# A change to a kernel

A Trainium2 kernel in Tile. Each change is traced through the code before it is run; then its result is given, and at the end why.

## The inputs

From the reference program:

~~~python
kernel_name = 'mk_conv_preact_d2_conv_nchw512_769f76'
~~~

The reference program's inputs, by name, type and shape:

~~~text
x: float32 [2, 512, 64, 64]
L0_conv_dw_w: float32 [512, 1, 3, 3]
L0_conv_dw_b: float32 [512]
L0_conv_ln_g: float32 [512]
L0_conv_ln_b: float32 [512]
L0_conv_off_w: float32 [512, 288]
L0_conv_off_b: float32 [288]
L0_conv_mask_w: float32 [512, 144]
L0_conv_mask_b: float32 [144]
L0_conv_in_w: float32 [512, 512]
L0_conv_in_b: float32 [512]
L0_conv_out_w: float32 [512, 512]
L0_conv_out_b: float32 [512]
L1_conv_Wq: float32 [64, 512]
L1_conv_Wk: float32 [64, 512]
L1_conv_Wv: float32 [512, 512]
L1_conv_align_w: float32 [64]
L1_conv_Wfc: float32 [512, 512]
L1_conv_bfc: float32 [512]
L1_conv_gamma: float32 [512]
L1_conv_beta: float32 [512]
~~~

## The kernel

This version passes the check below. Parts that the changes do not touch are left out, as marked.

~~~python
from collections import deque
from contextlib import ExitStack
from itertools import zip_longest
import concourse.bass as bass
import concourse.tile as tile
from concourse import mybir
from concourse.masks import make_identity
from concourse._compat import with_exitstack
F32 = mybir.dt.float32
I32 = mybir.dt.int32
AF = mybir.ActivationFunctionType
ALU = mybir.AluOpType
# ... lines 13 to 24 left out
G = 16
# ... lines 26 to 39 left out
def general_path(ctx: ExitStack, tc: tile.TileContext, t_in: dict, out: bass.AP):
# ... lines 41 to 78 left out
    with ExitStack() as l0:
# ... lines 80 to 83 left out
        sm = l0.enter_context(tc.tile_pool(name="l0small", bufs=2))
# ... lines 85 to 107 left out
        def build_table(n):
            for kb in range(KB):
                raw = []
                st = sm.tile([P, 8, 6], F32, name="gn_st")
                for h in range(2):
# ... lines 113 to 116 left out
                    raw.append(t)
# ... lines 118 to 236 left out
        urgent, lazy = deque(), deque()
        def step(queue):
            while queue:
                try:
                    next(queue[0])
                    return
                except StopIteration:
                    queue.popleft()
        def drain(queue):
            while queue:
                step(queue)
        lazy.append(build_table(0))
# ... lines 249 to 251 left out
        for n in range(NB):
            for t in range(NT):
# ... lines 254 to 258 left out
                if sub == 1 and ch + 1 < NCH:
                    urgent.append(features(n, ch + 1))
                if t == NT - 6 and n + 1 < NB:
                    drain(urgent)
                    lazy.append(build_table(n + 1))
                if t + 1 < NT:
                    urgent.append(sampling(n, t + 1))
                idx, wt = points.pop((n, t))
                acc = sm.tile([P, G, CG], F32, name="acc")
                for g in range(G):
# ... lines 269 to 279 left out
                    step(urgent)
                    step(lazy)
# ... lines 282 to 305 left out
    with ExitStack() as l1:
# ... lines 307 to 312 left out
        with ExitStack() as at:
            aw = at.enter_context(tc.tile_pool(name="l1w", bufs=1))
            kv = at.enter_context(tc.tile_pool(name="l1kv", bufs=1))
            wk2 = at.enter_context(tc.tile_pool(name="l1work", bufs=2))
            ps = at.enter_context(tc.tile_pool(name="l1ps", bufs=2, space=PSUM))
# ... lines 318 to 337 left out
            for n in range(NB):
# ... lines 339 to 346 left out
                for ch in range(NCH):
# ... lines 348 to 354 left out
                    xs.append(xt)
# ... lines 356 to 394 left out
                for qb in range(NCH):
# ... lines 396 to 436 left out
                    else:
                        last.append(ct)
# ... lines 439 to 467 left out
PR, PC = 4, 8
# ... lines 469 to 472 left out
NW = 25
NSEQ = NB * NCH
# ... lines 475 to 477 left out
LEAD = 4
SCORE_MAX = 6.0
@with_exitstack
def kernel_body(ctx: ExitStack, tc: tile.TileContext, t_in: dict, out: bass.AP):
    nc = tc.nc
    keep = ctx.enter_context(tc.tile_pool(name="keep", bufs=1))
    far = keep.tile([P, NSEQ], F32, name="far")
    sums = keep.tile([P, 2, 4 * G], F32, name="sums")
    nc.vector.memset(sums, 0.0)
# ... lines 487 to 491 left out
    again = window_path(tc, t_in, out, far, sums, al, beyond)
# ... lines 493 to 495 left out
def window_path(
    ctx: ExitStack, tc: tile.TileContext, t_in: dict, out: bass.AP, far: bass.AP, sums: bass.AP, al_max: bass.AP,
    beyond: bass.AP,
):
# ... lines 500 to 507 left out
    q_d = [[dram.tile([DQ, 2, CH], F32, name=f"wq{n}_{k}") for k in range(NCH // 2)] for n in range(NB)]
    v_d = [[dram.tile([7, P, 7, P], F32, name=f"wv{n}_{g}") for g in range(NG)] for n in range(NB)]
# ... lines 510 to 548 left out
    def group_norm(mv, k, small, psum):
        result = []
        for _ in group_norm_steps(mv, k, small, psum, result):
            pass
        return result
    with ExitStack() as l0:
# ... lines 555 to 557 left out
        sm = l0.enter_context(tc.tile_pool(name="w0small", bufs=1))
# ... lines 559 to 591 left out
        wf = [io.tile([P, C], F32, tag="res", name="wf", bufs=4) for _ in range(KB)]
# ... lines 593 to 615 left out
        def image_stats(n):
            mv = sm.tile([P, KB, 2], F32, name="gn_mv")
            room = [early[:, 0], early[:, 1], io.tile([P, CH], F32, name="xraw")] if n else []
            pieces, ahead = deque((kb, h) for kb in range(KB) for h in range(NCH)), deque()
            def refill():
                while len(ahead) < 3 and pieces:
                    k2, h2 = pieces.popleft()
                    ahead.append(room[len(pieces) % 3])
# ... lines 624 to 627 left out
            for kb in range(KB):
                st = sm.tile([P, NCH, 6], F32, name="gn_st")
                for h in range(NCH):
                    if n == 0:
                        t = img[kb][:, h * CH : (h + 1) * CH]
                    else:
                        refill()
                        t = ahead.popleft()
# ... lines 636 to 645 left out
        def project(i):
# ... lines 647 to 650 left out
            raws = deque()
            def read(kb):
                if i < 3:
                    raws.append(img[kb][:, lo * W : hi * W].rearrange("p (r c) -> p r c", c=W))
                else:
                    t = io.tile([P, ROWS + 2, W], F32, name="raw", bufs=3)
                    nc.sync.dma_start(t[:, : hi - lo, :].rearrange("p r c -> p (r c)"), x_v[n, :, kb, lo * W : hi * W])
                    raws.append(t[:, : hi - lo, :])
# ... lines 659 to 665 left out
            for kb in range(KB):
                nc.scalar.activation(
                    xn[:, kb, r0 : r0 + hi - lo, :], raws.popleft(),
# ... lines 669 to 751 left out
        def weights(i):
# ... lines 753 to 786 left out
            nc.vector.tensor_add(sums[:, 0], sums[:, 0], sx)
            nc.vector.tensor_add(sums[:, 1], sums[:, 1], rs)
# ... lines 789 to 806 left out
            at = sm.tile([P, G, 4, 32], F32, tag="tx", name="at")
            for b in range(4):
                part = slice(4 * b, 4 * b + 4)
                nc.scalar.copy(
                    at.rearrange("p g t w -> p w t g")[:, :NW, :, part],
# ... lines 812 to 814 left out
            for b in range(4):
                pt = ps.tile([P, 4, P], F32, tag="mm", name="p_tr")
                for g in range(4):
                    nc.tensor.transpose(pt[:, g, :], at[:, 4 * b + g].rearrange("p t w -> p (t w)"), ident)
# ... lines 819 to 831 left out
        def sample(i):
            n, ch = divmod(i, NCH)
            at = [awT[32 * t : 32 * t + NW].rearrange("w g (c s r p) -> w c r g s p", c=2, s=2, r=PR) for t in range(4)]
            for d0 in range(0, PR * PC, 4):
                pb = ps.tile([P, 4, 2 * PX * G], F32, tag="big", bufs=2, name="pb")
                for k in (0, 2, 1, 3):
                    r, c = divmod(d0 + k, PC)
                    off, t = SEL0 - (r * SX + c), c // 2
                    nc.tensor.matmul(
                        pb[:SN, k, :], sel[32 * t : 32 * t + NW, off : off + SN], at[t][:, c % 2, r], start=True, stop=True
# ... lines 842 to 883 left out
        def run(*generators):
            for gen in generators:
                for _ in gen:
                    pass
        class Chain:
            def __init__(self, stage, i):
                self.steps = stage(i) if 0 <= i < NSEQ else iter(())
            def __call__(self, steps=1):
                for _ in range(steps):
                    next(self.steps, None)
            def rest(self):
                for _ in self.steps:
# ... lines 896 to 952 left out
        def next_to_last(y, v, m, w):
# ... lines 954 to 960 left out
            for _ in range(4):
# ... lines 962 to 970 left out
        def last_period(y, v, m, _):
# ... lines 972 to 978 left out
            for _ in range(8):
                m()
                next(norm, None)
            for _ in norm:
# ... lines 983 to 1005 left out
        later, y, f = image_stats(1), Chain(sample, NSEQ), Chain(features, 2)
        def more():
            next(later, None)
        with tc.manual_schedule():
# ... lines 1010 to 1033 left out
            for _ in range(6):
# ... lines 1035 to 1043 left out
            for _ in range(3):
# ... lines 1045 to 1054 left out
            for _ in range(3):
# ... lines 1056 to 1067 left out
            for i in range(NSEQ):
                if i == NCH - 3:
                    run(later)
# ... lines 1071 to 1083 left out
    with ExitStack() as l1, tc.manual_schedule():
# ... lines 1085 to 1096 left out
        def ring_piece(name):
            taken.append(name)
            return piece(name)
        waiting = deque((n, qb, h) for h in range(2) for n in reversed(range(NB)) for qb in range(NCH))
        ready, free, stored = deque(), deque(), deque()
# ... lines 1102 to 1116 left out
        behind = deque()
        def store(queue):
            n, qb, h, ct = behind.popleft()
            queue.dma_start(out_v[n, :, 2 * h : 2 * h + 2, qb * CH : (qb + 1) * CH], ct)
        def put_out(late=False, queue=nc.scalar):
            n, qb, h, ct, xr = ready.popleft()
# ... lines 1123 to 1128 left out
            while behind:
                store(queue)
            nc.vector.tensor_add(ct, ct, xr)
            if late:
                behind.append((n, qb, h, ct))
            else:
                nc.gpsimd.dma_start(out_v[n, :, 2 * h : 2 * h + 2, qb * CH : (qb + 1) * CH], ct)
            free.append(xr)
            stored.append(ct)
            if len(stored) > 3:
                free.append(stored.popleft())
        def refill(queue):
            while waiting and len(free) > 1:
                fetch(lambda name: free.popleft(), queue)
        def fetch(new, queue):
            n, qb, h = waiting.popleft()
            xr = new("xr")
            queue.dma_start(xr, x1_d[n][qb][:, 2 * h : 2 * h + 2, :])
            ct = None
            if n + 1 < NB or qb < NCH - 2:
                ct = new("cr")
                queue.dma_start(ct, c_d[n][qb][:, 2 * h : 2 * h + 2, :])
            ready.append((n, qb, h, ct, xr))
        with ExitStack() as inner:
            wk = inner.enter_context(tc.tile_pool(name="w1work", bufs=1))
            ps = inner.enter_context(tc.tile_pool(name="w1ps", bufs=1, space=PSUM))
            def bank(name):
                return ps.tile([P, 4, HQ], F32, tag="A", name=name, bufs=4)
            def pair_bank(name):
                return bank(name).rearrange("p (a s) q -> p a (s q)", a=2)
            class Bank:
                def tile(self, shape, dtype, tag, name):
                    return pair_bank(name)[:, 0, :]
            ones = bnp.tile([P, P], F32, name="ones_k")
            nc.vector.memset(ones, 1.0)
            def normalize(t, k0, sc, bi):
                for r in range(2):
                    k = k0 + r
                    nc.scalar.activation(
                        t[:, r, :], t[:, r, :], AF.Identity, bias=bi[:, k : k + 1], scale=sc[:, k : k + 1]
                    )
            def load_chunk(n, ch, queue, name="xt"):
                halves = [piece(name) for _ in range(2)]
                for h in range(2):
                    queue.dma_start(halves[h], x1_d[n][ch][:, 2 * h : 2 * h + 2, :])
                return halves
            def load_pixels(n, i, queue):
                return [load_chunk(n, 2 * i + h, queue) for h in range(2)]
            def sum_pixels(engine, pair):
                (a_lo, a_hi), (b_lo, b_hi) = pair
                s = [piece("xs") for _ in range(4)]
                engine.tensor_add(s[0], b_lo, b_hi)
                engine.tensor_sub(s[1], s[0], a_lo)
                engine.tensor_sub(s[2], a_lo, b_lo)
                engine.tensor_sub(s[3], a_hi, s[1])
                return s
            def value_output(queue):
                t = [piece("wc") for _ in range(2)]
                for j in range(2):
                    queue.dma_start(t[j], wc_d[:, 2 * j : 2 * j + 2, :])
                return t
            def sum_value_output(wc):
                b = [x.rearrange("p r (l c) -> p l r c", l=2) for x in wc]
                t = [piece("wcs", (P, 2, 2, HC)) for _ in range(2)]
                nc.vector.tensor_sub(t[0][:, 0], b[0][:, 1], b[0][:, 0])
                nc.vector.tensor_sub(t[0][:, 1], b[1][:, 1], t[0][:, 0])
                nc.vector.tensor_sub(t[1][:, 0], b[1][:, 1], b[0][:, 1])
                nc.vector.tensor_sub(t[1][:, 1], t[0][:, 1], b[1][:, 0])
                return t
            def filling(even, odd, store, room=None):
                def finish(x, at, k):
                    if room:
                        o = room("vsum", (P, 2, 3, P))[:, :k]
                    else:
                        o = wk.tile([P, 2, 3, P], F32, tag="tt", name="vsum", bufs=LEAD + 1)[:, :k]
                    nc.vector.tensor_sub(o[:, :, 0, :], x[:, :, 0, :], x[:, :, 1, :])
                    nc.vector.tensor_add(
                        o[:, :, 1:3, :], o[:, :, 0, :].unsqueeze(2).to_broadcast([P, k, 2, P]), x[:, :, 2:4, :]
                    )
                    to = store[at : at + k].rearrange("j p b m -> p j b m")
                    nc.sync.dma_start(to[:, :, 0:4, :], x)
                    nc.sync.dma_start(to[:, :, 4:7, :], o)
# ... lines 1211 to 1224 stand in the diff
                nc.vector.tensor_sub(odd, odd, mid.to_broadcast([P, 2, 4, P]))
                yield
                finish(odd, 5, 2)
            def key_tile():
                return lent.tile([P, NCH // 2, CH], F32, tag="keys", name="keys")
            def query_tile():
                return lent.tile([P, 2, CH], F32, tag="q", name="q")
            keys = key_tile()
            def load_queries(n, k):
                q = query_tile()
                for h in range(2):
                    nc.gpsimd.dma_start(q[h * DQ : (h + 1) * DQ], q_d[n][k])
                return q
            class Chunk:
                def __init__(self, n, k):
                    self.n, self.k = n, k
# ... lines 1241 to 1246 stand in the diff
            PLACE = (0, 2, 4, 1, 5, 3, 6)
            rin = wk.tile([P, 2, CH], F32, name="rin")
            def blocks(t):
                return t.rearrange("p a (s q) -> p (a s) q", s=2)
            def transform(t):
                x = blocks(t)
                nc.vector.tensor_sub(x[:, 1], x[:, 1], x[:, 0])
            def produce(c, key, g):
                h, qh = ROW[key]
                for k in (g, g + 1):
                    i, u = divmod(k, 2)
                    p = pair_bank("pS")
                    for a in range(2):
                        r = slice(a * DQ, (a + 1) * DQ)
                        nc.tensor.matmul(
                            p[:, a, :], keys[r, i, (2 * u + h) * P : (2 * u + h + 1) * P], c.q[r, qh, :],
                            start=True, stop=True,
                        )
                    e = piece("e")
                    nc.scalar.activation(e.rearrange("p a q -> p (a q)"), p.rearrange("p a q -> p (a q)"), AF.Exp)
                    c.e[key, k] = e
            def add_total(c, qh, t, direct=False):
                parts = c.tot.setdefault(qh, [])
                if len(parts) == 2:
                    if direct:
                        nc.vector.tensor_add(parts[0], parts[0], t)
                    else:
                        nc.gpsimd.dma_start(parts[0], t, accum_op=ALU.add)
                        parts.reverse()
                else:
                    parts.append(piece("tot"))
                    nc.gpsimd.dma_start(parts[-1], t)
            def second_row(c, g):
                t0, t1 = c.e["e0", g], c.e["e1", g]
                nc.vector.tensor_sub(t0, t1, t0)
                nc.vector.tensor_add(t1, t1, c.e["e3", g])
                if g < NG:
                    add_total(c, 1, t1, g + 2 >= NG)
            def settle(c, key, g, direct=False):
                for k in (g, g + 1):
# ... lines 1287 to 1293 stand in the diff
                t, u = c.tot[qh]
                nc.vector.tensor_add(t, t, u)
            def total(c, qh):
                t = c.tot[qh][0]
                nc.vector.tensor_add(t[:, 1, :], t[:, 1, :], t[:, 0, :])
                nc.vector.tensor_add(t[:, 1, HQ:], t[:, 1, HQ:], t[:, 0, :HQ])
            def spread_total(c, qh):
                p = pair_bank("pr")[:, 0, :]
                nc.tensor.matmul(p, ones, c.tot.pop(qh)[0][:, 1, :], start=True, stop=True)
                scale_residual(c, qh, p)
                nc.scalar.copy(rin[:, qh, :], p)
            def load_residual(c, qh):
                x = load_chunk(c.n, 2 * c.k + qh, nc.gpsimd, "xq")
                for h in range(2):
                    c.e[f"e{2 * h + qh}", NG] = x[h]
            def norm_residual(c, qh):
                for h in range(2):
                    normalize(c.e[f"e{2 * h + qh}", NG], 2 * h, *norms[c.n])
            def scale_residual(c, qh, p):
                for h in range(2):
                    t = c.e[f"e{2 * h + qh}", NG]
                    nc.vector.tensor_mul(t, t, p.unsqueeze(1).to_broadcast([P, 2, CH]))
                    transform(t)
                if qh:
                    second_row(c, NG)
            def inner_sums(c, p, g):
                x = blocks(c.e[c.order[p][0], g])
                t = wk.tile([P, 3, HQ], F32, name="tt", bufs=LEAD + 1)
                nc.vector.tensor_sub(t[:, 0], x[:, 1], x[:, 3])
                nc.vector.tensor_add(t[:, 1:3], t[:, 0].unsqueeze(1).to_broadcast([P, 2, HQ]), x[:, 0:3:2])
                return t
            def load_values(c, p, g, queue):
                n, j = c.n, PLACE[c.order[p][1]]
                t = wk.tile([P, 7, P], F32, name="v", bufs=4)
                k = 4 if plain(c, p) else 7
                queue.dma_start(t[:, :k], (v_d[n][g][j] if g < NG else w_d[j])[:, :k])
                return t
            def plain(c, p):
                return c.end and p >= 5
            def fourth_block(v):
                nc.vector.tensor_sub(v[:, 4], v[:, 1], v[:, 3])
            def plain_products(c, p, g, v):
                ax, ay = c.acc
                x = blocks(c.e[c.order[p][0], g])
                for out, blk, op, first, final in (
                    (ax[:, 0], 0, x[:, 0], True, False), (ax[:, 1], 2, x[:, 2], False, True),
                    (ax[:, 2], 0, x[:, 1], True, False), (ax[:, 2], 2, x[:, 3], False, True),
                    (ay[:, 1], 3, x[:, 2], True, False), (ay[:, 2], 3, x[:, 3], True, False),
                    (ay[:, 0], 4, x[:, 0], False, True), (ay[:, 2], 4, x[:, 1], False, True),
                ):
                    nc.tensor.matmul(out, v[:, blk, :], op, start=(first and g == 0), stop=(final and g == NG))
            def products(c, p, g, v, t):
                if g == 0:
                    c.acc = bank("accx"), bank("accy")
                if plain(c, p):
                    plain_products(c, p, g, v)
                    return
                ax, ay = c.acc
                x = blocks(c.e[c.order[p][0], g])
                for out, blk, op, first, final in (
                    (ax[:, 0], 0, x[:, 0], True, False), (ax[:, 1], 2, x[:, 2], False, True),
                    (ax[:, 2], 4, t[:, 0], True, True),
                    (ay[:, 0], 3, t[:, 2], True, False), (ay[:, 1], 1, x[:, 1], False, True),
                    (ay[:, 2], 5, x[:, 3], True, False), (ay[:, 3], 6, t[:, 1], False, True),
                ):
                    nc.tensor.matmul(out, v[:, blk, :], op, start=(first and g == 0), stop=(final and g == NG))
            def first_copy(c):
                ax, ay = c.acc
                u = wk.tile([P, HQ], F32, name="u")
                nc.scalar.copy(u, ax[:, 0])
                return u
            def last_half(c, t, ch, qh, r):
                cb = 2 * ch + r
                nc.vector.tensor_mul(t[:, r, :], t[:, r, :], rin[:, qh, :])
                nc.scalar.activation(t[:, r, :], t[:, r, :], AF.Identity, bias=bfc[:, cb : cb + 1])
            def last_stats(c, t, ch, qh):
                kept[2 * c.k + qh, ch] = t
                for r in range(2):
                    nc.vector.bn_stats(bst[:, 2 * ch + r, c.n * NCH + 2 * c.k + qh, :], t[:, r, :])
            def finish(c, t, ch, qh):
                if not c.end:
                    nc.vector.tensor_mul(t, t, rin[:, qh, :].unsqueeze(1).to_broadcast([P, 2, CH]))
                for r in range(2):
                    cb = 2 * ch + r
                    if c.end:
                        nc.vector.tensor_mul(t[:, r, :], t[:, r, :], rin[:, qh, :])
                    nc.scalar.activation(t[:, r, :], t[:, r, :], AF.Identity, bias=bfc[:, cb : cb + 1])
                qb = 2 * c.k + qh
                if c.n + 1 == NB and c.k + 1 == NCH // 2:
                    kept[qb, ch] = t
                else:
                    nc.scalar.dma_start(c_d[c.n][qb][:, 2 * ch : 2 * ch + 2, :], t)
                yield
                for r in range(2):
                    nc.vector.bn_stats(bst[:, 2 * ch + r, c.n * NCH + qb, :], t[:, r, :])
            def collect(c, p, u, acc):
                ax, ay = acc
                m, form = c.m, c.order[p][1]
                if plain(c, p):
# ... lines 1393 to 1407 left out
                    else:
# ... lines 1409 to 1412 left out
                        yield from finish(c, most, 1, 1)
# ... lines 1414 to 1417 left out
                nc.vector.tensor_add(y[:, 0:2], u.unsqueeze(1).to_broadcast(bc), ax[:, 1:3])
                nc.vector.tensor_add(y[:, 2:4], y[:, 1].unsqueeze(1).to_broadcast(bc), ay[:, 0:2])
                nc.vector.tensor_add(y[:, 1], y[:, 3], ay[:, 2])
                nc.vector.tensor_sub(y[:, 2:4], y[:, 2:4], ay[:, 3].unsqueeze(1).to_broadcast(bc))
                yield
                if form == 0:
                    m["all"] = t
                elif form == 1:
                    nc.vector.tensor_add(t, t, m["all"])
                    for _ in range(7):
                        yield
                    yield from finish(c, t, 0, 0)
                elif form == 4:
                    nc.vector.tensor_add(t, t, m["all"])
                    m["high"] = t
                    if c.end:
                        m["low"] = m["all"]
                    m.pop("all")
                elif form == 2:
                    nc.vector.tensor_add(m["low"], m["low"], t)
                    nc.vector.tensor_add(m["high"], m["high"], t)
                elif form == 3:
                    high = m.pop("high")
                    nc.vector.tensor_add(high, high, t)
                    if c.end:
                        yield from finish(c, high, 0, 1)
                        nc.vector.tensor_add(t, t, m["low"])
                        m["most"] = t
                    else:
                        nc.vector.tensor_add(t, t, m["low"])
                        yield
                        for _ in zip_longest(finish(c, high, 0, 1), finish(c, t, 1, 1)):
                            yield
                elif form == 6:
                    if c.end:
                        most = m.pop("most")
                        nc.vector.tensor_add(most, most, t)
                        nc.vector.tensor_add(m["low"], m["low"], t)
                        yield
                        yield from finish(c, most, 1, 1)
                    else:
                        nc.vector.tensor_add(t, t, m["all"])
                        m["low"] = t
                else:
                    nc.vector.tensor_add(t, t, m.pop("low"))
                    yield
                    yield from finish(c, t, 1, 0)
            EVENTS = {}
            for key, slots in (
                ("e0", (-16, -14, -12, -10)), ("e2", (-7, -5, -3, -1)), ("e3", (2, 4, 6, 8)), ("e1", (11, 13, 15, 20))
            ):
                for k, l in enumerate(slots):
                    EVENTS.setdefault(l, []).append((key, 2 * k))
            class Attention:
                def __init__(self, n):
                    self.n = n
                    self.chunks = [Chunk(n, k) for k in range(NCH // 2)]
                    self.v, self.t, self.open, self.ends = {}, {}, [], []
                def before(self, l, c):
                    for done in self.open:
                        settle(*done)
                    self.open = []
                    for key, g in EVENTS.get(l, ()):
                        produce(c, key, g)
                        self.open.append((c, key, g))
                def sums(self, s):
                    if s < NCH // 2 * SLOTS:
                        k, l = divmod(s, SLOTS)
                        p, g = divmod(l, NG + 1)
                        self.t[s] = None if plain(self.chunks[k], p) else inner_sums(self.chunks[k], p, g)
                def fetch(self, s):
                    if s < NCH // 2 * SLOTS:
                        k, l = divmod(s, SLOTS)
                        self.v[s] = load_values(
                            self.chunks[k], *divmod(l, NG + 1), nc.scalar if s < 6 else nc.sync
                        )
                def at(self, l, c, s):
                    if l in (-7, 17):
# ... lines 1496 to 1503 stand in the diff
                        self.sums(s + 2)
                    up, down = l - (22 if c.end else 30), l - (28 if c.end else 40)
                    if 0 <= up <= NG:
                        nc.vector.tensor_add(c.e["e3", up], c.e["e0", up], c.e["e3", up])
                    if 0 <= down <= NG:
                        nc.vector.tensor_sub(c.e["e2", down], c.e["e2", down], c.e["e3", down])
                def slot(self, s):
                    k, l = divmod(s, SLOTS)
                    c = self.chunks[k]
                    nxt = self.chunks[k + 1] if k + 1 < NCH // 2 else None
                    self.fetch(s + 3)
                    if l % (NG + 1) == 0 and self.ends:
                        next(self.ends[-1], None)
                    if l == 20:
                        merge(c, 1)
                    self.before(l, c)
                    if nxt and l >= 43:
                        if l == 43:
                            nxt.q = load_queries(self.n, k + 1)
                        self.before(l - SLOTS, nxt)
                        self.at(l - SLOTS, nxt, s)
                    self.at(l, c, s)
                    if l == 21:
                        total(c, 1)
# ... lines 1528 to 1534 stand in the diff
                    if l + 1 < SLOTS and plain(c, (l + 1) // (NG + 1)):
                        fourth_block(self.v[s + 1])
                    products(c, p, g, self.v.pop(s), self.t.pop(s))
                    for e in self.ends[:-1] if g == 0 else self.ends:
                        next(e, None)
                    if g == NG:
                        self.ends = self.ends[-1:] + [
                            collect(c, p, None if plain(c, p) else first_copy(c), c.acc)
                        ]
                def rest(self):
                    for e in self.ends:
                        for _ in e:
                            pass
            def check(l):
                if l == 8:
                    nc.vector.tensor_reduce(over[:, 0:1], far, AX.X, ALU.max)
                    nc.vector.tensor_scalar(over[:, 0:1], over[:, 0:1], 0.0, 2.0, ALU.is_gt, ALU.mult)
                    nc.vector.tensor_reduce(over[:, 1:2], sums, AX.XY, ALU.max)
                    nc.vector.tensor_scalar(over[:, 1:2], over[:, 1:2], SUM_MAX, 2.0, ALU.is_gt, ALU.mult)
                    nc.vector.tensor_max(over[:, 0:1], over[:, 0:1], over[:, 1:2])
                if l == 11:
                    p = pair_bank("p_over")[:, 0, :]
                    nc.tensor.transpose(p[0:1, 0:P], over[:, 0:1], ident)
                    nc.tensor.matmul(p[0:1, P : P + 1], al_max[:, 1:2], al_max[:, 0:1], start=True, stop=True)
                    flag.append(p)
                if l == 12:
                    p = flag.pop()
                    most = over[0:1, 2:3]
                    nc.vector.tensor_reduce(most, p[0:1, 0 : P + 1], AX.X, ALU.max)
                    nc.vector.tensor_scalar(beyond, most, 1.0, None, ALU.is_gt)
            def values(t, pair, s, wc, wcs, x, between):
                cols = slice(t * P, (t + 1) * P)
                (a_lo, a_hi), (b_lo, b_hi) = pair
                bx, by = bank("pvx"), bank("pvy")
                def product(out, a, b):
                    for r in range(2):
                        nc.tensor.matmul(out, a[:, r, cols], b[:, r, :], start=(r == 0), stop=(r == 1))
                product(bx[:, 0], a_lo, wc[0][:, :, :HC])
                product(bx[:, 1], a_hi, wc[1][:, :, :HC])
                product(bx[:, 2], s[1], wcs[0][:, 1])
                u = piece("u", (P, 4, HQ))
                nc.scalar.copy(u[:, 0], bx[:, 0])
                product(by[:, 1], s[2], wcs[1][:, 0])
                product(by[:, 2], s[0], wcs[0][:, 0])
                product(by[:, 0], s[3], wc[1][:, :, HC:])
                product(by[:, 3], b_hi, wcs[1][:, 1])
                va, vb = [x[:, j].rearrange("p (k c) m -> p k (c m)", k=2) for j in range(2)]
                bc = [P, 2, HQ]
                nc.vector.tensor_add(va[:, 0], u[:, 0], bx[:, 1])
                nc.vector.tensor_add(u[:, 1], u[:, 0], bx[:, 2])
                between(1)
                nc.vector.tensor_add(u[:, 2:4], u[:, 1].unsqueeze(1).to_broadcast(bc), by[:, 1:3])
                nc.vector.tensor_add(vb, u[:, 3].unsqueeze(1).to_broadcast(bc), by[:, 0:2])
                nc.vector.tensor_sub(va[:, 1], u[:, 2], by[:, 3])
                between(2)
            pixels = {i: [[piece("xt") for _ in range(2)] for _ in range(2)] for i in range(2)}
            def fill_pixels(i, h, r, queue):
                queue.dma_start(pixels[i][h][r], x1_d[0][2 * i + h][:, 2 * r : 2 * r + 2, :])
            fill_pixels(0, 0, 0, nc.gpsimd)
            for h in range(2):
                for r in range(2):
                    fill_pixels(1, h, r, nc.sync)
            for h, r in ((0, 1), (1, 0), (1, 1)):
                fill_pixels(0, h, r, nc.gpsimd)
            wc = value_output(nc.gpsimd)
            weights = [piece("wform", (P, 2, 4, P)) for _ in range(2)]
            for h in range(2):
                for j in range(2):
                    nc.sync.dma_start(
                        weights[h][:, j].rearrange("p (r c) m -> p r (c m)", r=2),
                        t_in["wfcT"].rearrange("(h r p) m -> h p r m", p=P, r=2)[h][:, :, j * HC : (j + 1) * HC],
                    )
            def second_norm():
                mv = bnp.tile([P, KB, 2], F32, name="mv2")
                for k in range(KB):
                    nc.vector.bn_aggr(mv[:, k, :], stats2[1][:, k, :, :].rearrange("p a b -> p (a b)"))
                yield
                yield from group_norm_steps(mv, KB, bnp, Bank(), norms[1])
            norms = [norm0, []]
            later = second_norm()
            for x in pixels[0]:
                for h in range(2):
                    normalize(x[h], 2 * h, *norms[0])
            psums = {0: sum_pixels(nc.vector, pixels[0])}
            wcs = sum_value_output(wc)
            fill = deque([filling(*weights, w_d)])
            def step(count):
                while fill and count:
                    if next(fill[0], 0) == 0:
                        fill.popleft()
                    else:
                        count -= 1
            EARLY = {
                (1, 1): ("e0", 0), (1, 3): ("e0", 2), (2, 1): ("e0", 4), (2, 3): ("e2", 0),
                (3, 0): ("e0", 6), (3, 1): ("e2", 2), (3, 2): ("e2", 4), (3, 3): ("e2", 6),
            }
            for n in range(NB):
                at = Attention(n)
                first = at.chunks[0]
                for i in range(NCH // 2):
                    if 0 < i < 3 or n and i == 0:
                        k = i + 1 if i else 1
                        pixels[k] = load_pixels(n, k, nc.gpsimd)
                    pk = pair_bank("pk")
                    for h in range(2):
                        for kb in range(KB):
                            nc.tensor.matmul(
                                pk[:, h, :], wkq[:, kb, h : h + 2].rearrange("p h d -> p (h d)"),
                                pixels[i][h][kb // 2][:, kb % 2, :], start=(kb == 0), stop=(kb == KB - 1),
                            )
                    qt = piece("qt", (P, CH))
                    for h in range(2):
                        rk, rq = slice(h * DQ, (h + 1) * DQ), slice((1 - h) * DQ, (2 - h) * DQ)
                        nc.scalar.activation(qt[rq], pk[rq, h, :], AF.Tanh)
                        nc.scalar.activation(keys[rk, i, :], pk[rk, h, :], AF.Tanh)
                    nc.scalar.activation(qt, qt, AF.Identity, scale=al)
                    for h in range(2):
                        nc.scalar.dma_start(q_d[n][i][:, h, :], qt[(1 - h) * DQ : (2 - h) * DQ, :])
                    if i == 0:
                        first.q = load_queries(n, 0)
                    if i:
                        psums[i] = sum_pixels(nc.vector, pixels[i])
                    for t in range(4):
                        if t % 2 == 0:
# ... lines 1659 to 1664 stand in the diff
                                    settle(*done)
                                produce(first, *event)
                                at.open = [(first, *event, i == 3)]
                            step(2)
                        values(t, pixels[i], psums[i], wc, wcs, raw[-1], between)
                        if t in (1, 2) and i + 1 < NCH // 2:
                            for h in range(2):
                                normalize(pixels[i + 1][t - 1][h], 2 * h, *norms[n])
                        if t % 2:
                            g = 2 * i + t // 2
                            fill.append(filling(*raw, v_d[n][g], piece if g + 1 == NG else None))
                        if i == 3 and t == 2:
                            for s in range(3):
# ... lines 1678 to 1693 stand in the diff
                    if n + 1 < NB:
                        if l == 47:
                            pixels[0] = load_pixels(n + 1, 0, nc.gpsimd)
                        if l == 49:
                            wc = value_output(nc.sync)
                        if l == 51:
                            wcs = sum_value_output(wc)
                        if l in (52, 53):
                            for h in range(2):
                                normalize(pixels[0][l - 52][h], 2 * h, *norms[n + 1])
                        if l == 55:
                            psums[0] = sum_pixels(nc.vector, pixels[0])
                    if n + 1 == NB:
                        check(l)
                    if n + 1 == NB and l >= 22:
                        if l == 47:
                            for _ in batch_norm(0):
                                pass
                        if l > 47:
                            put_out(True, nc.scalar if l < SLOTS - 3 else nc.sync)
                        if l == 57:
                            put_out(True)
                        if l > 49:
                            refill(nc.gpsimd)
                        if l == 22:
                            room = key_tile()
                            spare = deque((room[:, 0:2], room[:, 2:4]))
                        live = 3 + sum(last + g >= l for last in (28, 36, 45, 54) for g in range(NG + 1))
                        if waiting and (spare or live + len(taken) + 2 <= 37):
                            fetch(lambda name: spare.popleft() if spare else ring_piece(name), nc.gpsimd)
                if n + 1 == NB:
                    while waiting and len(taken) + 2 <= 34:
                        fetch(ring_piece, nc.sync)
                    for _ in at.ends.pop():
                        pass
                    refill(nc.sync)
                    for _ in batch_norm(1):
                        pass
                at.rest()
        fin = l1.enter_context(tc.tile_pool(name="w1fin", bufs=8, reuse_waits="tile"))
        for _ in range(min(4, len(waiting))):
            fetch(lambda name: fin.tile([P, 2, CH], F32, tag="f", name=name), nc.sync)
        while ready:
            if len(ready) == 1:
                flag.append(nc.values_load(beyond[0:1, 0:1], min_val=0, max_val=1,
                                           skip_runtime_bounds_check_because="a comparison's result"))
            put_out()
            refill(nc.sync)
        return flag.pop()
def _arrays(inputs):
    import numpy as np
    a = {k: np.asarray(v) for k, v in inputs.items()}
    d = {k: a[k] for k in ("x", "L0_conv_in_w", "L0_conv_in_b", "L0_conv_out_w", "L1_conv_Wv")}
    for k in ("L0_conv_dw_b", "L0_conv_ln_g", "L0_conv_ln_b", "L0_conv_out_b",
              "L1_conv_bfc", "L1_conv_gamma", "L1_conv_beta"):
        d[k] = a[k].reshape(KB, P).T
    d["L0_conv_dw_w"] = a["L0_conv_dw_w"].reshape(KB, P, 9).transpose(1, 0, 2)
    ow = a["L0_conv_off_w"].reshape(C, GP, 2)
    ob = a["L0_conv_off_b"].reshape(GP, 2)
    d["om_w"] = np.concatenate([ow[:, :, 0], ow[:, :, 1], a["L0_conv_mask_w"]], 1)
    d["om_b"] = np.concatenate([ob[:, 0], ob[:, 1], a["L0_conv_mask_b"]])
    d["wqT"], d["wkT"], d["wfcT"] = (a[f"L1_conv_{k}"].T for k in ("Wq", "Wk", "Wfc"))
    d["L1_conv_align_w"] = a["L1_conv_align_w"].reshape(DQ, 1)
    pix, pt = np.arange(P)[:, None], np.arange(GP)[None, :]
    d["grid"] = np.concatenate([pix % W + pt % NP // 3, pix // W + pt % NP % 3], 1)
    d["gidx"] = np.broadcast_to(pt // NP, (P, GP))
    pos = np.arange(NQ)[None, :, None] * P + pix[:, :, None] + np.array(CORNERS)[None, None, :]
    row, col = pos // WP, pos % WP
    d["maskq"] = ((row >= 1) & (row <= H) & (col >= 1) & (col <= W)).reshape(P, NQ * 4)
    d["gmat"] = (pix // 16 == np.arange(P)[None, :] // 16) / 16.0
    for k in ("grid", "gidx", "maskq", "gmat"):
        d[k] = d[k].astype(np.float32)
    return {k: np.ascontiguousarray(v) for k, v in d.items()}
def kernel(**inputs):
    import concourse.bacc as _bacc
    from concourse.bass_utils import run_bass_kernel_spmd as _run
    nc = _bacc.Bacc("TRN2", target_bir_lowering=False, num_devices=1)
    arrays, aps = {}, {}
# ... lines 1772 to 1779 left out
~~~

## The check

Each version is built for the chip and then run in the instruction-level simulator with its race detector on. The run must end, and the outputs must be finite and agree with the reference within bounds. A version can fail by a data race, a semaphore race, a deadlock, NaN or inf, wrong values, a read of memory that it has not written, or a refusal by the build. The simulator fills memory that was never written with NaN and refuses most reads of bytes that still belong to an earlier tile. Tile gives a tile its slot at its first write; tiles of one tag take their slots in the order in which the code first writes them, while other ready work may be reordered; a deadlock over slots is found when the kernel is built.

## Change 1, to the kernel above

~~~diff
--- before.py
+++ after.py
@@ -1211,14 +1211,14 @@
                 for x in (even, odd):
                     nc.vector.tensor_add(x[:, :, 1, :], x[:, :, 1, :], x[:, :, 3, :])
                 yield
+                nc.vector.tensor_sub(even[:, 1], even[:, 1], odd[:, 1])
+                yield
+                finish(even, 0, 2)
+                yield
                 finish(odd, 2, 2)
-                yield
-                nc.vector.tensor_sub(even[:, 1], even[:, 1], odd[:, 1])
                 yield
                 mid = piece("vform", (P, 2, 4, P))[:, :1]
                 nc.vector.tensor_sub(mid[:, 0], even[:, 0], even[:, 1])
-                yield
-                finish(even, 0, 2)
                 yield
                 finish(mid, 4, 1)
                 yield
@@ -1241,6 +1241,7 @@
                     self.end = n + 1 == NB and k + 1 == NCH // 2
                     self.order = END if self.end else ORDER
                     self.e, self.tot, self.m, self.q = {}, {}, {}, None
+                    self.later = deque()
             ROW = {"e0": (0, 0), "e1": (0, 1), "e2": (1, 0), "e3": (1, 1)}
             ORDER = (("e0", 0), ("e2", 1), ("e1", 6), ("e3", 4), ("e3", 2), ("e0", 3), ("e2", 5))
             END = (("e0", 0), ("e2", 1), ("e3", 4), ("e3", 2), ("e0", 3), ("e1", 6), ("e2", 5))
@@ -1287,7 +1288,10 @@
                     e = c.e[key, k]
                     transform(e)
                     if key in ("e0", "e2"):
-                        add_total(c, 0, e, direct)
+                        if direct and key == "e2":
+                            c.later.append(e)
+                        else:
+                            add_total(c, 0, e, direct)
                     if key == "e1":
                         second_row(c, k)
             def merge(c, qh):
@@ -1496,8 +1500,8 @@
                         load_residual(c, int(l > 0))
                     if l in (-3, 20):
                         norm_residual(c, int(l > 0))
-                    if l in (5, 23):
-                        spread_total(c, int(l > 5))
+                    if l in (5 if c.k else 6, 23):
+                        spread_total(c, int(l > 6))
                     if l in (9, 33):
                         nc.vector.reciprocal(rin[:, int(l > 9), :], rin[:, int(l > 9), :])
                     if l in (6, 24):
@@ -1528,7 +1532,11 @@
                         self.sums(s + 3)
                     if l + LEAD not in (8, 24, 26):
                         self.sums(s + LEAD)
+                    for _ in range(min(len(c.later), 2 if s else 0)):
+                        add_total(c, 0, c.later.popleft(), True)
                     if l == 4:
+                        while c.later:
+                            add_total(c, 0, c.later.popleft(), True)
                         merge(c, 0)
                         total(c, 0)
                     p, g = divmod(l, NG + 1)
@@ -1659,6 +1667,9 @@
                             raw = []
                         raw.append(piece("vform", (P, 2, 4, P)))
                         def between(stage):
+                            if (i, t, stage) == (3, 3, 2):
+                                at.sums(0)
+                                at.sums(1)
                             event = EARLY.get((i, t))
                             if event and stage == 2:
                                 for done in at.open:
@@ -1678,16 +1689,16 @@
                                 at.fetch(s)
                     pixels.pop(i)
                     psums.pop(i)
-                for s in range(LEAD):
+                for s in range(2, LEAD):
                     at.sums(s)
                 for s in range(NCH // 2 * SLOTS):
                     if s == 0:
                         at.at(-7, first, s)
-                    if s == 2:
+                    if s == 3:
                         at.at(-3, first, s)
                     at.slot(s)
-                    if s < 5:
-                        step(2)
+                    if s < 3 or 7 < s < 13:
+                        step(1)
                     if n == 0 and s in (92, 94, 96, 98, 101, 103):
                         next(later, None)
                     l = s - (NCH // 2 - 1) * SLOTS
~~~

### Trace

1. Hunks in order.
   - `filling`: `finish(even, 0, 2)` and the sub on `even[:, 1]` move ahead of `finish(odd, 2, 2)`. This touches `v_d`/`w_d` rows, `vsum` (tag "tt" or a piece) and `mid`.
   - `Chunk`: a new deque `later`.
   - `settle`: direct e2 tiles go to `later`.
   - `at`: `spread_total(c, 0)` moves to l = 6 for chunk 0. This touches bank tag "A", `rin[:, 0]` and e0/e2 at index NG.
   - `slot`: drains `later` two at a time, and fully at l == 4.
   - `between`: `at.sums(0)` and `at.sums(1)` at (3, 3, 2), taking two "tt" slots.
   - Main loop: sums start at 2, the residual norm moves to s = 3, and fill steps become `step(1)` at s = 0–2 and 8–12.

2. Does `filling` still store the same numbers? Old order: add block 3 to block 1, store odd at 2–3, `even[:, 1] -= odd[:, 1]`, form mid, store even at 0–1, store mid at 4, `odd -= mid`, store odd at 5–6. In the new order `finish(even, 0, 2)` follows the sub that changes even, and nothing writes even later. `finish` writes only `o` and DRAM, so odd is still untouched when stored at 2–3. The later `tensor_sub(odd, odd, mid...)` overwrites odd while the DMA from it may be in flight. That is a write after a read on a pool tile, both traced, so Tile places the wait. All seven rows get the old values, and there are still seven yields.

3. Do the steps suffice for the last filling? `step` spends a count per yield, and exhaustion pops without spending. Each `values` call gives `step(2)` twice, so a pair t = 0, 1 offers 8 counts. A filling uses 7, and the eighth `next` runs its final `finish`. In n = 0 the weights finish in the first pair, g = 0 in the next, and g = 6 in i = 3, t = 2–3. Only g = 7 remains. It needs eight `step(1)` calls: s = 0, 1, 2 and 8, 9, 10, 11, 12. That is 3 + 5 = 8, and the eighth runs `finish(odd, 5, 2)`. In n = 1 the first pair finds `fill` empty and the rest matches.

4. Is each row of `v_d[n][7]` stored before it is loaded? `fetch(s + 3)` opens slot s.
   - p = 0 uses form 0, so PLACE gives row 0. It is wanted by slot 7 and fetched in slot 4. Calls: s = 0 does the adds, s = 1 the sub, s = 2 `finish(even, 0, 2)`. Stored in time.
   - p = 1 uses form 1, row 2, slot 16, fetched at s = 13. `finish(odd, 2, 2)` runs at s = 8.
   - p = 2 uses form 6, row 3, fetched at s = 22.
   - p = 3 uses form 4, row 5, slot 34, fetched at s = 31. Its store is at s = 12.
   - Row 4 is stored at s = 10, row 6 at s = 12, both needed later.

   Under the old order row 0 would have come too late with single steps; the reorder closes that.

5. Do lengthened lives of even and odd overfill the pieces? `piece` is in left-out lines, so its count is unseen. Around s = 12, live tiles are e0, e2, e3 (24), e1 (2), residuals (2), totals for qh 1 (2), odd, a vsum and about one collect tile: about 33. Around s = 20 the unchanged part already holds about 30 e tiles, 4 residuals, a total or two and collect tiles, about 37, with odd long gone. The new peak lies below one the kernel already reaches.

6. Can the early sums jam tag "tt"? It has `LEAD + 1` = 5 slots. At (3, 3, 2) sums 0 and 1 take two. The following `step(2)` makes one vsum for g = 6, released by its two stores, which wait on nothing later. Then sums 2 and 3, and slot 0 asks for sums 4 before `products` frees sums 0: five live, with the vsum's slot among them. Strict rotation would want sums 0's slot here, and sums 4 would wait until the PE has run `products` of slot 0. l + LEAD skips 8, so sums 9 is made at l = 5 and sums 8 at l = 6. At l = 9 rotation would then want sums 9's slot before its own product, and that order is in the unchanged lines of a version that passes. Slots come from whichever is free, and five suffice. The vsum for g = 7 goes to `piece` through `room`, outside this tag.

7. Do sums 0 and 1 read finished data? They read e0 at g = 0 and 1, produced at (1, 1) and settled, thus transformed, at (1, 3). `at`, `i` and `t` are the enclosing function's current values when `between` runs, so the test fires once per n. `range(2, LEAD)` avoids a repeat, and `self.t` keys 0 and 1 are popped in slots 0 and 1.

8. Does `later` lose or double an addend? `direct` is true only for events opened at i = 3: (e0, 6), (e2, 2), (e2, 4), (e2, 6). The e0 pair is still added at once. e2 tiles 2–5 queue at (3, 2) and (3, 3) onward, and 6–7 in slot 0's `before`, after `transform`. Slot 0 drains none, slots 1, 2, 3 drain two each, making six. At l == 4 the `while` is empty, then `merge` runs. `tot[0]` already has two parts from e0 tiles 0 and 1, so `direct` takes the vector branch. No e2 tile is altered before `down` ≥ 0, which is at l = 28 or later. Other chunks settle with `direct=False` and leave the deque empty.

9. Is the residual still ready? `at.at(-7)` loads at s = 0, `at.at(-3)` normalizes before slot 3, and merge and total run in slot 4. In slot 6 `at` calls `spread_total` before `self.sums(s + 2)`, so sums 8 reads e0 at NG scaled. `int(l > 6)` gives 0 at 5 and 6, and 1 at 23. The reciprocal at l = 9 follows the copy into `rin`. Later chunks keep l = 5.

10. Banks at l = 6: accx and accy hold two of four; `produce` takes two for e3 tiles 4 and 5, and pr takes the first freed by its Exp, issued earlier on ScalarE. The PE waits on work already in front, so no cycle. pr is read by the multiplies and the copy in that same slot and is free before the new accumulators at l = 9. The one `start=True, stop=True` matmul has its own bank, so it cannot clear the accumulators' bits, which per the Trainium skill's PSUM page are cleared over the whole bank.

11. Weighing: no new operand breaks an engine rule, and no fault was reached. The riskiest new access is the slot 4 load of row 0 of `v_d[n][7]`, closed by `finish(even, 0, 2)` run by `step(1)` at s = 2. Next is the "tt" sharing, closed by five slots against five live sums. The residual doubt is the unseen `piece` count. The forecast is a pass.

Verdict before the run: it passes the check (chance of passing: 88 in 100).

### Result

The version passed the check. It also gave the right result on a Trainium2 chip.

## Why change 1 passed

A near version produced NaN or inf:

~~~text
NonfiniteError: wv0_7_91 has 114688 nan elements, 100%
~~~

From that version to this one:

~~~diff
--- before.py
+++ after.py
@@ -1698,5 +1698,5 @@
                         at.at(-3, first, s)
                     at.slot(s)
-                    if s in (0, 1, 2, 8, 9, 10, 11):
+                    if s < 3 or 7 < s < 13:
                         step(1)
                     if n == 0 and s in (92, 94, 96, 98, 101, 103):
~~~

The easiest place to break is the last `filling`, for g = 7. Only the `step(1)` calls of the slot loop serve it. It has seven yields, so its last store, `finish(odd, 5, 2)`, runs only on the eighth `next`. `s < 3 or 7 < s < 13` gives 3 + 5 = 8 calls: `finish(even, 0, 2)` at s = 2, `finish(odd, 2, 2)` at s = 8, `finish(mid, 4, 1)` at s = 10 and the last store at s = 12.

The loads come later. Row 0 is fetched at s = 4, row 2 at s = 13. With `("e1", 6)` third in `ORDER` and `PLACE[6]` = 6, row 6 is fetched at s = 22, and row 5 at s = 31.

The near version lists s = 0, 1, 2, 8, 9, 10, 11: seven calls. The generator stops at its seventh yield and rows 5 and 6 of `v_d[0][7]` are not stored before those loads. The message names `wv0_7_91` and 114688 elements, which is 128·7·128, exactly one row; likely row 6, the first one fetched. The rule is from the code: each row must be stored before `load_values` reads it. NaN fill is the simulator's; on a chip the load would return whatever HBM held (not run).

The trace in hindsight. Step 3 decided it, by counting eight `next` calls against 3 + 5; step 4 set the stores against the fetches.

Step 4 is false at "p = 2 uses form 6, row 3": `PLACE[6]` is 6, so row 6 is fetched at s = 22. Its store at s = 12 still precedes that; row 3 belongs to form 5, p = 6.

Step 5 rested on the left-out lines of `piece`; the build and run settle that doubt. Step 6 took "tt" slots not to be in strict rotation; the result supports that there is no deadlock. Its "released by its two stores" is off: in `finish` only the second `dma_start` reads `o`, the first reads `x`; the conclusion does not change. Step 11 named row 0 as the riskiest load; the near run failed on a row of the final `finish`, likely row 6.

To carry over. When a generator's work is spread over fewer or later `step` calls, count every `next` including the one that runs the code after the last yield, and compare each store's slot with the first fetch of its row.
